# A change to a kernel

A Trainium2 kernel in raw Bass. Each change is traced through the code before it is run; then its result is given, and at the end why.

## The inputs

From the reference program:

~~~python
kernel_name = 'mk_sandwich_d2_jaxref_r8_ab87f9'
~~~

The reference program's inputs, by name, type and shape:

~~~text
L0_attn_hidden_states: float32 [2, 1024, 256]
L0_attn_W_qkv: float32 [256, 6144]
L0_attn_W_ab: float32 [256, 2080]
L0_attn_conv_w: float32 [6144, 4]
L0_attn_A_log: float32 [16]
L0_attn_dt_bias: float32 [16]
L0_attn_o_norm_w: float32 [128]
L0_attn_W_o: float32 [2048, 256]
L0_ffn_gate_w: int32 [1024, 256]
L0_ffn_gate_scale: float32 [1024]
L0_ffn_up_w: int32 [1024, 256]
L0_ffn_up_scale: float32 [1024]
L0_ffn_down_w: int32 [256, 1024]
L0_ffn_down_scale: float32 [256]
L1_attn_W_qkv: float32 [256, 768]
L1_attn_b_qkv: float32 [768]
L1_attn_W_dense: float32 [256, 256]
L1_attn_b_dense: float32 [256]
L1_ffn_w_router: float32 [256, 16]
L1_ffn_we1: float32 [16, 256, 128]
L1_ffn_we3: float32 [16, 256, 128]
L1_ffn_we2: float32 [16, 128, 256]
L1_ffn_ws1: float32 [256, 512]
L1_ffn_ws3: float32 [256, 512]
L1_ffn_ws2: float32 [512, 256]
~~~

## The kernel

This version passes the check below. Parts that the changes do not touch are left out, as marked.

~~~python
from contextlib import ExitStack
import numpy as np
import concourse.bass as bass
from concourse import mybir
F32 = mybir.dt.float32
BF16 = mybir.dt.bfloat16
I32 = mybir.dt.int32
ALU = mybir.AluOpType
ACT = mybir.ActivationFunctionType
AX = mybir.AxisListType
ds = bass.ds
P = 128
B, T, D = 2, 1024, 256
NC = T // P
# ... lines 15 to 31 left out
AH, AD = 16, 16
# ... lines 33 to 39 left out
class PerSlot:
    def __init__(self, sem, n, lead=1):
        self.sem, self.n, self.lead = sem, n, lead
    def after(self, s):
        return (s + self.lead + 1) * self.n
    def step(self, s, k):
        return (s + self.lead) * self.n + k
    def before(self, s):
        return (s + self.lead) * self.n
class Counter:
    def __init__(self, sem):
        self.sem, self.v = sem, 0
# ... lines 52 to 59 left out
    def sem(self, name, ctx=None):
        x = (ctx or self.ctx).enter_context(self.nc.semaphore(name))
        if ctx is not None:
            self.phase.append(x)
        return x
# ... lines 65 to 71 left out
def residual_and_norm(nc, tools, tag, bank, ident, half, X, Y, put, x_in=None, store=None, loads_ahead=None):
    DEPTH = 4
    AHEAD = 2
    with ExitStack() as ctx:
# ... lines 76 to 98 left out
        with nc.Block() as block:
# ... lines 100 to 112 left out
            def _(dve):
                if x_in is not None:
                    dve.wait_ge(x_loaded, 16 * B)
                if Y:
# ... lines 117 to 122 left out
                    nc.vector.tensor_scalar(rstd[:, :, :, 0], mv[:, :, :, 1], LN_EPS, None, ALU.add).then_inc(y_var, 1)
# ... lines 124 to 140 left out
                nc.vector.tensor_scalar(rstd2[:, :, :, 0], mv2[:, :, :, 1], LN_EPS, None, ALU.add).then_inc(x_var, 1)
# ... lines 142 to 149 left out
            def _(pool):
                if Y:
# ... lines 152 to 155 left out
                    for t in range(NC * B):
                        pool.wait_ge(y_normed, t + 1)
                        nc.gpsimd.tensor_tensor(X[:, t // B, t % B, :], X[:, t // B, t % B, :], yn[:, t // B, t % B, :],
                                                ALU.add).then_inc(x_added, 1)
# ... lines 160 to 188 left out
class BlockNorm:
# ... lines 190 to 201 left out
        sem = lambda name: tools.sem(tag + "_" + name, ctx)
# ... lines 203 to 206 left out
    def dve_stats_y(self, dve, n, made=None, quads=None):
# ... lines 208 to 218 left out
        nc.vector.tensor_scalar(self.rstd[:, 4 * n:4 * n + 4], self.mv[:, 4 * n:4 * n + 4, 1], LN_EPS, None, ALU.add).then_inc(self.y_var, 1)
# ... lines 220 to 228 left out
    def dve_stats_x(self, dve, n):
# ... lines 230 to 238 left out
        nc.vector.tensor_scalar(self.rstd2[:, 4 * n:4 * n + 4], self.mv2[:, 4 * n:4 * n + 4, 1], LN_EPS, None, ALU.add).then_inc(self.x_var, 1)
# ... lines 240 to 251 left out
    def pool_y(self, pool, n):
# ... lines 253 to 256 left out
        for j in range(4):
# ... lines 258 to 260 left out
            nc.gpsimd.tensor_tensor(self.X[:, c, b, :], self.X[:, c, b, :], self.yn[:, t % 2, :], ALU.add).then_inc(self.x_added, 1)
# ... lines 262 to 285 left out
def delta_rule(nc, tools, bank, cst, X, Xc, Acc, A_qkv, A_ab, A_conv, A_alog, A_dt, A_onorm, A_wo):
    ident, half, cumsum_mask, ones, ident16, causal16, level_masks = cst
    with ExitStack() as ctx:
        def sb(name, shape, dt=F32):
            return tools.sb("dr_" + name, shape, dt, ctx)
        def sem(name):
            return tools.sem("dr_" + name, ctx)
# ... lines 293 to 308 left out
        S = sb("S", [P, U, P])
# ... lines 310 to 330 left out
        with ExitStack() as ctx1, nc.Block() as block:
# ... lines 332 to 364 left out
            def _(pe):
                pe.wait_ge(ab_loaded, 64)
                for c in range(NC):
                    for b in range(B):
                        t = (c * B + b) * 2 * H
                        for k in range(KD):
                            last = nc.tensor.matmul(bank[0][:, t:t + 2 * H], Xc[:, c, k, b, HALO:CW], Wab[:, k, :],
                                                    start=(t == 0 and k == 0), stop=(k == KD - 1), skip_group_check=True)
# ... lines 373 to 404 left out
            def _(dve):
                nc.vector.tensor_tensor(sel[:], ident[:, 0:H], ident[:, H:2 * H], ALU.add).then_inc(sel_steps, 1)
                dve.wait_ge(sel_steps, 1)
                nc.vector.tensor_tensor(sel[:], sel[:], ident[:, 2 * H:3 * H], ALU.add).then_inc(sel_steps, 1)
# ... lines 409 to 415 left out
                nc.vector.tensor_tensor(z[:], ab[:, :, 0:H], dtb_all, ALU.add).then_inc(abs_steps, 1)
# ... lines 417 to 421 left out
                nc.vector.scalar_tensor_tensor(g_all[:], z[:], 0.0, absz[:], ALU.max, ALU.add).then_inc(g_steps, 1)
# ... lines 423 to 427 left out
                nc.vector.tensor_scalar(beta[:], beta[:], 1.0, None, ALU.add).then_inc(beta_steps, 1)
# ... lines 429 to 503 left out
        def per_slot(name, n, first):
            x = PerSlot(sem(name), n, lead=2)
            if first > -2:
                credited.append((x.sem, (first + 2) * n))
# ... lines 508 to 594 left out
        with nc.Block() as block:
            @block.sync
            def _(sp):
# ... lines 598 to 621 left out
                def inverse_to_memory(s):
                    sp.wait_ge(base_done.sem, base_done.step(s, 1))
# ... lines 624 to 636 left out
                def pair_of_heads(q, more):
                    for c in range(NC):
# ... lines 639 to 652 left out
                        if more and c == NC - 3:
                            for i in range(6):
                                sp.wait_ge(projected.sem, projected.step(s, i + 1))
                                settled()
                                sp.wait_ge(convolved.sem, convolved.step(s, i + 1))
# ... lines 658 to 671 left out
            def _(pool):
# ... lines 673 to 690 left out
                def base_case(s, first, last):
                    if first == 1:
                        pool.wait_ge(am_in.sem, am_in.before(s))
                        pool.wait_ge(x_out.sem, x_out.before(s))
                    for k in range(first, last):
                        n = BLK - 1 - k
                        prod = Dm[:, 0:k * n].rearrange("p (i j) -> p i j", j=n)
                        if k > 1:
                            pool.wait_ge(base_steps.sem, base_steps.step(s, 2 * (k - 1)))
# ... lines 700 to 702 left out
                        pool.wait_ge(base_steps.sem, base_steps.step(s, 2 * k - 1))
                        nc.gpsimd.tensor_tensor(Db[:, 0:k, k + 1:], Db[:, 0:k, k + 1:], prod, ALU.add).then_inc(base_steps.sem, 1)
                def base_out(s):
# ... lines 706 to 708 left out
                    pool.wait_ge(base_done.sem, base_done.step(s, 1))
# ... lines 710 to 738 left out
                def out_factors(s, c):
# ... lines 740 to 743 left out
                    pool.wait_ge(f_steps.sem, f_steps.step(s, 1))
                    nc.gpsimd.tensor_tensor(f2[:], f1[:], r, ALU.mult).then_inc(f_steps.sem, 1)
                    pool.wait_ge(f_steps.sem, f_steps.step(s, 2))
                    settled()
                    nc.gpsimd.tensor_scalar(f3[:], f2[:], 1.0 / DK, LN_EPS * DK, ALU.mult, ALU.add).then_inc(f_steps.sem, 1)
                    pool.wait_ge(f_steps.sem, f_steps.step(s, 3))
                    nc.gpsimd.tensor_tensor(f4[:], f3[:], half_u[:, 0:U], ALU.pow).then_inc(f_steps.sem, 1)
                    pool.wait_ge(f_steps.sem, f_steps.step(s, 4))
# ... lines 752 to 775 left out
            def _(act):
# ... lines 777 to 780 left out
                def first_tap(s, i, silu_done=None):
                    kind, hh = i // 2, i % 2
                    act.wait_ge(projected.sem, projected.step(s, i + 1))
# ... lines 784 to 787 left out
                def qk_to_silu(s, c):
                    act.wait_ge(convolved.sem, convolved.step(s - 1, 4))
# ... lines 790 to 846 left out
                def copy_level(s, c, l):
                    T, X = Tm[:, (c - 1) % 2], Xm[:, ring(c, -1)]
                    for gi in range(2):
                        act.wait_ge(tx_ready.sem, tx_ready.step(s, 2 * (l - FIRST) + gi + 1))
# ... lines 851 to 913 left out
            def _(dve):
                def convolve(s, i):
# ... lines 916 to 919 left out
                    for j in range(1, TAPS):
                        if j == 1:
                            dve.wait_ge(tapped.sem, tapped.step(s, i + 1))
                        else:
                            dve.wait_ge(taps.sem, taps.step(s, n + j - 1))
                        ins = nc.vector.scalar_tensor_tensor(out, src[:, :, j:j + P], cw[:, hh, kind, j:j + 1], out,
                                                             ALU.mult, ALU.add)
                        ins.then_inc((taps if j < TAPS - 1 else convolved).sem, 1)
                def right_sides(s, c):
# ... lines 929 to 931 left out
                    for u in range(U):
                        nc.vector.scalar_tensor_tensor(RHS[:, u, :], bank[5][:, u * P:(u + 1) * P], vecB[:, 0, u:u + 1],
                                                       Vn[:, ring(c, -2), u, :], ALU.mult, ALU.add).then_inc(rhs_ready.sem, 1)
# ... lines 935 to 955 left out
                def add_out(s, c):
                    dve.wait_ge(out_ready.sem, out_ready.after(s))
                    acc = Acc[:, (c - 2) % NC, :, :].rearrange("p b d -> p (b d)")
                    nc.vector.tensor_tensor(acc, acc, bank[7][:], ALU.add).then_inc(out_added.sem, 1)
                def copy_norms(s):
                    dve.wait_ge(ss_ready.sem, ss_ready.after(s))
                    dve.wait_ge(nk_ready.sem, nk_ready.before(s))
                    nc.vector.tensor_scalar(ss[:, U:2 * U], bank[3][:, ss_at], L2_EPS, None, ALU.add).then_inc(ss_copied.sem, 1)
                    dve.wait_ge(k_summed.sem, k_summed.after(s))
                    nc.vector.tensor_scalar(ss[:, 0:U], ssk[:], L2_EPS, None, ALU.add).then_inc(ss_copied.sem, 1)
# ... lines 966 to 971 left out
                def make_am(s, c):
# ... lines 973 to 975 left out
                    for u in range(U):
                        dve.wait_ge(kq_ready.sem, kq_ready.step(s, u // 2 + 1))
# ... lines 978 to 982 left out
                def mask_level(s, l):
                    for gi in range(2):
                        dve.wait_ge(at_ready.sem, at_ready.step(s, 2 * (l - FIRST) + gi + 1))
# ... lines 986 to 1037 left out
            def _(pe):
                def project(s, c, i, W_wait=None):
# ... lines 1040 to 1042 left out
                    if i == 0 and c > -2:
                        pe.wait_ge(convolved.sem, convolved.step(s - 1, 5))
                    elif i == 1 and c > -2:
                        pe.wait_ge(convolved.sem, convolved.before(s))
                    elif i > 1:
                        pe.wait_ge(convolved.sem, convolved.step(s, i - 1))
# ... lines 1049 to 1052 left out
                def project_gate(s, c, front, W_wait=None):
# ... lines 1054 to 1056 left out
                    for b in range(B):
                        for k in range(KD):
                            last = nc.tensor.matmul(bank[4][:, b * 2 * P:(b + 1) * 2 * P], Xc[:, (c - 2) % NC, k, b, HALO:CW],
                                                    Wg[:, k, :, :], start=(b == 0 and k == 0), stop=(k == KD - 1),
                                                    skip_group_check=True)
# ... lines 1062 to 1066 left out
                def sum_decays(s, c, hp):
                    pe.wait_ge(k_copied.sem, k_copied.after(s))
                    nc.tensor.matmul(bank[7][:], ident16[:], causal16[:], start=True, stop=False, skip_group_check=True)
                    for hh in range(2):
                        last = nc.tensor.matmul(bank[7][:].rearrange("p (b h n) -> p b h n", b=B, h=2)[:, :, hh, :],
                                                Sel[:, ds(2 * hp + hh, 1), :].rearrange("p a n -> p (a n)"),
                                                GT[:, (c + 1) % NC, :].rearrange("p (b n) -> p b n", b=B),
                                                start=False, stop=True, skip_group_check=True)
# ... lines 1075 to 1087 left out
                def sum_squares(s):
                    pe.wait_ge(q_squared.sem, q_squared.after(s))
                    pe.wait_ge(ss_copied.sem, ss_copied.before(s))
                    for u in range(U):
                        at = ss_at.start + u
                        last = nc.tensor.matmul(bank[3][:, at:at + 1], Qsq[:, u, :], ones[:, 0:1], start=True, stop=True)
# ... lines 1094 to 1127 left out
                def output(s, W_wait=None):
# ... lines 1129 to 1131 left out
                    for b in range(B):
                        for hh in range(2):
                            last = nc.tensor.matmul(bank[7][:, b * D:(b + 1) * D], ZT[:, 2 * b + hh, :], Wo[:, hh, :],
                                                    start=(b == 0 and hh == 0), stop=(hh == 1), skip_group_check=True)
# ... lines 1136 to 1138 left out
                def multiply_at(s, c, l):
                    A, T = AM[:, ring(c, -1), :, 0, :], Tm[:, (c - 1) % 2]
# ... lines 1141 to 1144 left out
                    for gi in range(2):
# ... lines 1146 to 1148 left out
                        if l > FIRST:
                            pe.wait_ge(tx_copied.sem, tx_copied.step(s, 2 * (l - FIRST - 1) + gi + 1))
                            settled()
                        for u in range(2):
# ... lines 1153 to 1157 left out
                            elif l == 5:
                                for r in (0, 64):
                                    last = nc.tensor.matmul(b[r + 32:r + 64, u * 32:(u + 1) * 32], A[r:r + 32, v, r + 32:r + 64],
                                                            T[r:r + 32, v, r:r + 32], start=True, stop=True, tile_position=(r, r + 32))
                            else:
                                last = nc.tensor.matmul(b[64:P, u * 64:(u + 1) * 64], A[0:64, v, 64:P], T[0:64, v, 0:64],
                                                        start=True, stop=True, tile_position=(0, 64))
                        last.then_inc(at_ready.sem, 1)
                def multiply_tx(s, c, l):
                    x = Xm[:, ring(c, -1)]
                    for gi in range(2):
                        b = bank[2 + gi]
                        pe.wait_ge(masked.sem, masked.step(s, 2 * (l - FIRST) + gi + 1))
                        if l > FIRST:
                            settled()
                        for u in range(2):
# ... lines 1174 to 1181 left out
                            elif l == 5:
                                nc.tensor.matmul(b[32:64, 128 + u * 32:128 + (u + 1) * 32], x[32:64, v, 32:64], W5[32:64, v, :],
                                                 start=True, stop=True, tile_position=(32, 32))
                                for r in (0, 64):
                                    last = nc.tensor.matmul(b[r:r + 32, 256 + u * 32:256 + (u + 1) * 32], W5[r + 32:r + 64, v, :],
                                                            x[r + 32:r + 64, v, r + 32:r + 64], start=True, stop=True,
                                                            tile_position=(r + 32, r))
                            else:
                                last = nc.tensor.matmul(b[0:64, 256 + u * 64:256 + (u + 1) * 64], W6[64:P, v, :], x[64:P, v, 64:P],
                                                        start=True, stop=True, tile_position=(64, 0))
# ... lines 1192 to 1245 left out
class FfnWeights:
# ... lines 1247 to 1275 left out
    def convert(self, engine, act, i):
        act.wait_ge(self.piece_loaded[i], 16)
        engine.tensor_scalar(self.Wf[:, i // 2, (i % 2) * FI:(i % 2 + 1) * FI], self.Wi[:, i % self.DEPTH, :], -128.0, None,
                             ALU.add).then_inc(self.made, 1)
class AttentionWeights:
    LOADED = 16 * (2 * KD + 3)
    def __init__(self, tools, ctx, first, A_wq, A_bq, A_cs, A_wv, A_bv):
        self.A = A_wq, A_bq, A_cs, A_wv, A_bv
        self.QP = tools.sb("at_QP", [P, 3, 2, KD, B, T], BF16, ctx)
        self.Wq = tools.sb("at_Wq", [P, KD, 4, D], F32, first)
        self.Wv = tools.sb("at_Wv", [P, KD, D], F32, first)
        self.bq = tools.sb("at_bq", [P, 4, KD], F32, first)
        self.cs = tools.sb("at_cs", [P, 2, T], F32, first)
        self.bv = tools.sb("at_bv", [P, D], F32, first)
        self.loaded = tools.sem("at_w_loaded", first)
# ... lines 1291 to 1298 left out
def ffn_to_queries(nc, tools, bank, ident, half, X, XT, Yt, sums, ffn, att, experts):
    IT = FI // P
    with ExitStack() as ctx:
        def sb(name, shape, dt=F32):
            return tools.sb("fq_" + name, shape, dt, ctx)
        def sem(name):
            return tools.sem("fq_" + name, ctx)
# ... lines 1306 to 1337 left out
        with nc.Block() as block:
# ... lines 1339 to 1486 left out
            def _(dve):
# ... lines 1488 to 1499 left out
                def rotate(n, i):
# ... lines 1501 to 1505 left out
                    for part, dst in ((0, QF), (1, Qs)):
                        tab = cs[:, part, n * 2 * P:(n + 1) * 2 * P].rearrange("p (a n) -> p a n", a=1).broadcast_to([P, B, 2 * P])
                        last = nc.vector.scalar_tensor_tensor(per_batch(dst[:, i % 2, :]), per_batch(bank[p + part][:]),
                                                              bq[:, 2 * a + part, m:m + 1], tab, ALU.add, ALU.mult)
                    last.then_inc(rotated, 1)
                    dve.wait_ge(rotated, k + 1)
                    nc.vector.tensor_tensor(QF[:, i % 2, :], QF[:, i % 2, :], Qs[:, i % 2, :], ALU.add).then_inc(summed, 1)
# ... lines 1513 to 1522 left out
                def add_values(n):
                    for j in range(4):
                        c, b = tile(n, j)
                        dve.wait_ge(v_ready, 4 * n + j + 1)
                        nc.vector.tensor_tensor(Yt[:, c, b, :], bank[4 + j % 2][:, 0:D], bv[:], ALU.add).then_inc(v_added, 1)
# ... lines 1528 to 1572 left out
                    if more:
                        n1.dve_apply_y(dve, r + 1)
                    take_rest(r - 1, 1)
                    rotate(r - 1, 2)
                    take_lo(r - 1, 1)
                    gated(r, 7)
                    if more:
                        n1.dve_stats_x(dve, r + 1)
                    take_rest(r - 1, 2)
                    rotate(r - 1, 3)
                    take_lo(r - 1, 2)
                    add_values(r - 1)
                    take_rest(r - 1, 3)
                    if more:
                        n1.dve_norm_x(dve, r + 1, n2.transposed, 4 * (r - 1) + 2)
                    take_lo(r - 1, 3)
                    scale_y(r)
                last = NBLK - 1
                n2.dve_stats_y(dve, last, y_scaled)
                n2.dve_apply_y(dve, last)
                n2.dve_stats_x(dve, last)
                n2.dve_norm_x(dve, last)
                for i in range(4):
                    rotate(last, i)
                    if i > 0:
                        take_lo(last, i - 1)
                    take_rest(last, i)
                add_values(last)
                take_lo(last, 3)
            @block.gpsimd
            def _(pool):
                n1.pool_y(pool, 0)
                n1.pool_x(pool, 0)
                n1.pool_y(pool, 1)
                n1.pool_x(pool, 1)
                for r in range(1, NBLK):
                    n2.pool_y(pool, r - 1)
                    n2.pool_x(pool, r - 1)
                    if r + 1 < NBLK:
                        n1.pool_y(pool, r + 1)
                        n1.pool_x(pool, r + 1)
                n2.pool_y(pool, NBLK - 1)
                n2.pool_x(pool, NBLK - 1)
        tools.clear()
def attend(nc, tools, PS, bank, ident16, causal16, diag16, XT, Yt, sums, weights):
    with ExitStack() as ctx:
        def sb(name, shape, dt=F32):
            return tools.sb("at_" + name, shape, dt, ctx)
        def sem(name):
            return tools.sem("at_" + name)
        TERMS = ((0, 0), (0, 1), (1, 0), (1, 1), (0, 2), (2, 0))
        MR = 3
        ROWS = MR + len(TERMS) * AD
        RQ = 3
        STRIP = 32
        QP = weights.QP
        V = Yt[:].rearrange("p c b (h d) -> p c b h d", d=AD)
        qs = sb("qs", [ROWS, RQ, B, T], BF16)
        ks = sb("ks", [ROWS, RQ, B, T], BF16)
        zrow = sb("zrow", [MR, T], BF16)
        mx = sb("mx", [P, B, NC])
        mrest = sb("mrest", [P, B, NC])
        mp = sb("mp", [P, MR, B, NC], BF16)
        Vu = sb("Vu", [P, 2, B, NC, STRIP])
        OT = sb("OT", [B * STRIP, 2, T])
        first = [kt * NC - kt * (kt - 1) // 2 for kt in range(4)] + [0, 26, 29, 31]
        PT = sb("PT", [P, B, 32, P])
        AOT = XT[:].rearrange("p k (b t) -> p k b t", b=B)
        pieces = [(kt, i, 4 - i % 4) for kt in range(NC) for i in sorted({kt} | {j for j in range(0, NC, 4) if j > kt})]
        NPC = len(pieces)
        heads_loaded = [sem(f"heads_loaded{i}") for i in range(RQ)]
        LOADS = B + 2 * len(TERMS)
        rows_set = sem("rows_set")
        scored = PerSlot(sem("scored"), B * NC, lead=0)
        maxed = PerSlot(sem("maxed"), B * NC, lead=0)
        max_split = PerSlot(sem("max_split"), 4, lead=0)
        max_turned = PerSlot(sem("max_turned"), 1, lead=0)
        max_copied = [PerSlot(sem(f"max_copied{b}"), 1, lead=0) for b in range(B)]
        scored_t = PerSlot(sem("scored_t"), B * NPC, lead=0)
        exped = PerSlot(sem("exped"), B * NPC, lead=0)
# ... lines 1653 to 1658 stand in the diff
            @block.sync
            def _(sp):
                def load_head(h):
                    loaded = heads_loaded[h % RQ]
                    if h >= RQ:
                        sp.wait_ge(scored_t.sem, scored_t.after(h - RQ))
                    r = (h % 8) * AD
                    for n, parts in enumerate(TERMS):
                        at = MR + n * AD
                        for a, dst in enumerate((qs, ks)):
                            sp.dma_start(dst[at:at + AD, h % RQ, :, :], QP[r:r + AD, parts[a], a, h // 8, :, :]).then_inc(loaded, 16)
                    if h == 0:
                        sp.wait_ge(rows_set, 1)
                    for b in range(B):
                        sp.dma_start(qs[0:MR, h % RQ, b, :], zrow[:]).then_inc(loaded, 16)
                def store_head(h):
                    out = stored[h % 2]
                    sp.wait_ge(kept.sem, kept.after(h))
                    r = (h % 8) * AD
                    for b in range(B):
                        o = b * STRIP
                        sp.dma_start(AOT[r:r + AD, h // 8, b, :], OT[o:o + AD, h % 2, :]).then_inc(out.sem, 16)
                        sp.dma_start(sums[r:r + AD, h // 8, b, :], OT[o + AD:o + 2 * AD, h % 2, :]).then_inc(out.sem, 16)
                for h in range(AH):
                    load_head(h)
                    if h >= RQ + 1:
                        store_head(h - RQ - 1)
                for h in range(AH - RQ - 1, AH):
                    store_head(h)
                for i in range(2):
                    sp.wait_ge(stored[i].sem, stored[i].after(AH // 2 - 1))
            @block.gpsimd
            def _(pool):
                nc.gpsimd.memset(zrow[:], 0.0).then_inc(rows_set, 1)
                nc.gpsimd.memset(ks[0:MR, 0, :, :], 1.0).then_inc(rows_set, 1)
                nc.gpsimd.memset(ks[0:MR, 1:RQ, :, :], 1.0).then_inc(rows_set, 1)
                nc.gpsimd.memset(Vu[:, :, :, :, AD:], 1.0).then_inc(rows_set, 1)
                for h in range(AH):
                    if h >= 2:
                        pool.wait_ge(pv_ready.sem, pv_ready.after(h - 2))
                    nc.gpsimd.tensor_copy(Vu[:, h % 2, :, :, 0:AD], V[:, :, :, h, :].rearrange("p c b d -> p b c d")).then_inc(v_staged.sem, 1)
            @block.tensor
            def _(pe):
                def score(s, i):
                    if i == 0:
                        pe.wait_ge(heads_loaded[s % RQ], 16 * LOADS * (s // RQ + 1))
                    for b in range(B):
                        if i == 0 and s > 0:
                            pe.wait_ge(max_copied[b].sem, max_copied[b].after(s - 1))
                        if i > 0:
                            pe.wait_ge(maxed.sem, maxed.step(s, B * (i - 1) + b + 1))
                        for g4 in range(i // 4 + 1):
                            cols = min(4, i + 1 - g4 * 4) * P
                            diag = g4 == i // 4
                            bk = bank[2 * b + g4]
                            last = nc.tensor.matmul(bk[:, 0:cols], qs[:, s % RQ, b, i * P:(i + 1) * P],
                                                    ks[:, s % RQ, b, g4 * 4 * P:g4 * 4 * P + cols], start=True, stop=not diag,
                                                    skip_group_check=True)
                            if diag:
                                last = nc.tensor.matmul(bk[:, cols - P:cols], ident16[:], diag16[:], start=False, stop=True,
                                                        skip_group_check=True)
                        last.then_inc(scored.sem, 1)
                def turn_max(s):
                    pe.wait_ge(max_split.sem, max_split.after(s))
                    for b in range(B):
                        for i in range(NC):
                            last = nc.tensor.matmul(bank[2 * b + i // 4][0:MR, (i % 4) * P:(i % 4 + 1) * P], mp[:, :, b, i], ident16[:],
                                                    start=True, stop=True)
                    last.then_inc(max_turned.sem, 1)
                def score_t(s, n):
                    kt, i, tiles = pieces[n]
                    for b in range(B):
                        if n == 0:
                            pe.wait_ge(max_copied[b].sem, max_copied[b].after(s))
                            if s > 0:
                                pe.wait_ge(exped.sem, exped.step(s - 1, B * (NPC - 1) + b + 1))
                        else:
                            pe.wait_ge(exped.sem, exped.step(s, B * (n - 1) + b + 1))
                        bk = bank[4 + b]
                        diag = i == kt
                        last = nc.tensor.matmul(bk[:, 0:tiles * P], ks[:, s % RQ, b, kt * P:(kt + 1) * P],
                                                qs[:, s % RQ, b, i * P:(i + tiles) * P], start=True, stop=not diag,
                                                skip_group_check=True)
                        if diag:
# ... lines 1743 to 1764 stand in the diff
                    score(0, i)
                turn_max(0)
                for s in range(AH):
                    before, more = s > 0, s + 1 < AH
                    score_t(s, 0)
# ... lines 1770 to 1782 stand in the diff
                    score_t(s, 4)
                    if before:
                        pv(s - 1, 7)
                    score_t(s, 5)
                    if more:
                        score(s + 1, 3)
                    score_t(s, 6)
                    if more:
                        score(s + 1, 4)
# ... lines 1792 to 1814 stand in the diff
                    for n, (kt, i, tiles) in enumerate(pieces):
                        at = first[kt] + i - kt
                        for b in range(B):
                            act.wait_ge(scored_t.sem, scored_t.step(s, B * n + b + 1))
                            nc.scalar.activation(PT[:, b, at:at + tiles, :], bank[4 + b][:, 0:tiles * P].rearrange("p (a n) -> p a n", n=P),
                                                 ACT.Exp, scale=AD ** -0.5).then_inc(exped.sem, 1)
                def copy_max(s, b):
                    act.wait_ge(max_turned.sem, max_turned.after(s))
                    nc.scalar.activation(qs[0:MR, s % RQ, b, :], PS[0:MR, 2 * b:2 * b + 2, :].rearrange("p a n -> p (a n)"), ACT.Copy
                                         ).then_inc(max_copied[b].sem, 1)
                copy_max(0, 1)
                for s in range(AH):
                    exps(s)
                    if s + 1 < AH:
                        copy_max(s + 1, 1)
            @block.vector
            def _(dve):
                def row_max(s, i):
                    for b in range(B):
                        dve.wait_ge(scored.sem, scored.step(s, B * i + b + 1))
                        nc.vector.reduce_max(mx[:, b, i:i + 1], PS[:, 2 * b:2 * b + 2, :].rearrange("p a n -> p (a n)")[:, 0:(i + 1) * P],
                                             axis=AX.X).then_inc(maxed.sem, 1)
                def split_max(s):
                    dve.wait_ge(maxed.sem, maxed.after(s))
                    if s > 0:
                        dve.wait_ge(max_turned.sem, max_turned.after(s - 1))
                    nc.vector.tensor_scalar(mp[:, 0], mx[:], -1.0, None, ALU.mult).then_inc(max_split.sem, 1)
                    dve.wait_ge(max_split.sem, max_split.step(s, 1))
                    nc.vector.scalar_tensor_tensor(mrest[:], mx[:], -1.0, mp[:, 0], ALU.mult, ALU.subtract).then_inc(max_split.sem, 1)
                    dve.wait_ge(max_split.sem, max_split.step(s, 2))
                    nc.vector.tensor_copy(mp[:, 1], mrest[:]).then_inc(max_split.sem, 1)
                    dve.wait_ge(max_split.sem, max_split.step(s, 3))
                    nc.vector.tensor_tensor(mp[:, 2], mrest[:], mp[:, 1], ALU.subtract).then_inc(max_split.sem, 1)
                def copy_max(s, b):
                    dve.wait_ge(max_turned.sem, max_turned.after(s))
                    nc.vector.tensor_copy(qs[0:MR, s % RQ, b, :], PS[0:MR, 2 * b:2 * b + 2, :].rearrange("p a n -> p (a n)")
                                          ).then_inc(max_copied[b].sem, 1)
                def keep_out(s):
# ... lines 1853 to 1859 stand in the diff
                        dve.wait_ge(stored[i].sem, stored[i].after(3))
                    nc.vector.reciprocal(sums[part], sums[part]).then_inc(inverted, 1)
                    dve.wait_ge(inverted, b + 1)
                    nc.vector.tensor_tensor(AOT[part], AOT[part], sums[part], ALU.mult)
                for i in range(NC):
                    row_max(0, i)
                split_max(0)
                copy_max(0, 0)
                for s in range(AH):
                    more = s + 1 < AH
                    for i in range(NC):
                        if more:
                            row_max(s + 1, i)
                        if i == 2 and s > 0:
                            keep_out(s - 1)
                    if s in (11, 12):
                        divide_first(s - 11)
                    if more:
                        split_max(s + 1)
                        copy_max(s + 1, 0)
                keep_out(AH - 1)
class ExpertWeights:
    NE = NSH + E
    GROUP = 4
    def __init__(self, tools, ctx, A_wr, A_tri, A_w1, A_w3, A_w2, A_wd, A_bd):
        self.A = A_wr, A_tri, A_w1, A_w3, A_w2, A_wd, A_bd
        self.first = [tools.sb(f"ex_W{i}_shared", [P, KD, NSH, EH], F32, ctx) for i in (1, 3)]
        self.first.append(tools.sb("ex_W2_shared", [P, NSH, D], F32, ctx))
        self.Wr = tools.sb("ex_Wr", [P, KD, E], F32, ctx)
        self.tri = tools.sb("ex_tri", [P, E, E], F32, ctx)
        self.Wdn = tools.sb("at_Wdn", [P, KD, D], F32, ctx)
        self.bd = tools.sb("at_bd", [P, D], F32, ctx)
        self.shared_loaded = tools.sem("ex_shared_loaded")
        self.group_loaded = [tools.sem(f"ex_group{i}_loaded") for i in range(E // self.GROUP)]
    def load_part(self, sp, tiles, lo, hi, loaded):
        A_wr, A_tri, A_w1, A_w3, A_w2, A_wd, A_bd = self.A
        for tile_, A_w in ((tiles[0], A_w1), (tiles[1], A_w3)):
            for k in range(KD):
                sp.dma_start(tile_[:, k], A_w[lo:hi, k * P:(k + 1) * P, :].rearrange("e p h -> p e h")).then_inc(loaded, 16)
        sp.dma_start(tiles[2], A_w2[lo:hi].rearrange("e p d -> p e d")).then_inc(loaded, 16)
    def load_shared(self, sp):
        A_wr, A_tri, A_w1, A_w3, A_w2, A_wd, A_bd = self.A
        for k in range(KD):
            sp.dma_start(self.Wdn[:, k, :], A_wd[k * P:(k + 1) * P, :]).then_inc(self.shared_loaded, 16)
        sp.dma_start(self.bd[:], A_bd.partition_broadcast(P)).then_inc(self.shared_loaded, 16)
        sp.dma_start(self.Wr[:], A_wr.rearrange("(k p) e -> p k e", p=P)).then_inc(self.shared_loaded, 16)
        sp.dma_start(self.tri[:].rearrange("p e f -> p (e f)"), A_tri.partition_broadcast(P)).then_inc(self.shared_loaded, 16)
        self.load_part(sp, [w[:] for w in self.first], 0, NSH, self.shared_loaded)
    SHARED = 16 * (KD + 3 + 2 * KD + 1)
    def room(self, tools, ctx):
        self.rest = [tools.sb(f"ex_W{i}", [P, KD, E, EH], F32, ctx) for i in (1, 3)] + [tools.sb("ex_W2", [P, E, D], F32, ctx)]
    def load_group(self, sp, g):
        lo, hi = g * self.GROUP, (g + 1) * self.GROUP
        self.load_part(sp, [self.rest[0][:, :, lo:hi, :], self.rest[1][:, :, lo:hi, :], self.rest[2][:, lo:hi, :]], NSH + lo, NSH + hi,
                       self.group_loaded[g])
    GROUP_LOADED = 16 * (2 * KD + 1)
    def up(self, i, k, e):
        return self.first[i][:, k, e, :] if e < NSH else self.rest[i][:, k, e - NSH, :]
    def down(self, e):
        return self.first[2][:, e, :] if e < NSH else self.rest[2][:, e - NSH, :]
def dense_to_output(nc, tools, bank, ident, half, X, XT, Yt, sums, out, weights):
    NE = weights.NE
    TE = 4 * E
    RING_CW = 4
    with ExitStack() as ctx:
        def sb(name, shape, dt=F32):
            return tools.sb("do_" + name, shape, dt, ctx)
        def sem(name):
            return tools.sem("do_" + name)
        weights.room(tools, ctx)
        sg = sb("sg", [P, 2, 4 * P])
        gT = sb("gT", [P, 2, 4 * P])
        cwB = sb("cwB", [P, RING_CW, 4 * P])
        lgT = sb("lgT", [E, 4 * P])
        mx = sb("mx", [P, 4, 1])
        pr = sb("pr", [P, 4, E])
        den = sb("den", [P, 4, 1])
        above = sb("above", [P, 4, E, E])
        equal = sb("equal", [P, 4, E, E])
        rank = sb("rank", [P, 4, E, 1])
# ... lines 1940 to 1958 left out
        exped = sem("exped")
# ... lines 1960 to 1973 left out
        with nc.Block() as block:
# ... lines 1975 to 2003 left out
            def _(pe):
# ... lines 2005 to 2051 left out
                def down(n, e):
# ... lines 2053 to 2056 left out
                    for j in range(4):
                        last = nc.tensor.matmul(bank[4 + j // 2][:, (j % 2) * D:(j % 2 + 1) * D], gT[:, e % 2, j * P:(j + 1) * P],
                                                weights.down(e), start=(e == 0 and j % 2 == 0), stop=(e == NE - 1), skip_group_check=True)
# ... lines 2060 to 2084 left out
            def _(act):
# ... lines 2086 to 2094 left out
                def exp_router(n):
                    act.wait_ge(steps, 9 * n + 2)
                    nc.scalar.activation(pr[:], pr[:], ACT.Exp).then_inc(exped, 1)
# ... lines 2098 to 2126 left out
            def _(dve):
# ... lines 2128 to 2132 left out
                def add_bias(n):
                    for j in range(4):
                        c, b = tile(n, j)
                        dve.wait_ge(d_ready, 4 * n + j + 1)
                        nc.vector.tensor_tensor(Yt[:, c, b, :], bank[6 + j % 2][:, 0:D], weights.bd[:], ALU.add).then_inc(d_added, 1)
# ... lines 2138 to 2147 left out
                def route_probs(n):
                    dve.wait_ge(exped, n + 1)
                    nc.vector.tensor_reduce(den[:, :, 0], pr[:], AX.X, ALU.add).then_inc(steps, 1)
# ... lines 2151 to 2162 left out
                def route_ties(n):
# ... lines 2164 to 2168 left out
                    nc.vector.tensor_tensor(above[:], above[:], equal[:], ALU.add).then_inc(steps, 1)
                def route_weights(n):
                    dve.wait_ge(steps, 9 * n + 8)
                    nc.vector.tensor_reduce(rank[:, :, :, 0], above[:], AX.X, ALU.add).then_inc(steps, 1)
# ... lines 2173 to 2178 left out
                    w(nc.vector.tensor_reduce(den[:, :, 0], cw[:], AX.X, ALU.add), 3)
# ... lines 2180 to 2217 left out
                for n in range(NBLK):
                    more = n + 1 < NBLK
                    for e in range(2 if n == 0 else 0, NE):
# ... lines 2221 to 2225 left out
                        if not more:
                            continue
# ... lines 2228 to 2268 left out
def two_layers(nc, A, out):
    with ExitStack() as ctx:
        tools = Tools(nc, ctx)
        PS = ctx.enter_context(nc.psum_tensor("PS", [P, 8, 512], F32))
        bank = [PS[:, i, :] for i in range(8)]
# ... lines 2274 to 2287 left out
        with nc.Block() as block:
            @block.sync
            def _(sp):
                at = 0
                for t, n in ((ident, P), (cumsum_mask, P), (level_masks, 64 * (LEVELS - 1)), (causal, U * P)):
                    dst = t[:].rearrange("p a n -> p (a n)") if t is level_masks else t[:]
                    sp.dma_start(dst, A["masks"][:, at:at + n]).then_inc(consts_loaded, 16)
                    at += n if t is not cumsum_mask else 3 * P
# ... lines 2296 to 2324 left out
        with ExitStack() as c1:
# ... lines 2326 to 2328 left out
            with ExitStack() as c3:
                first = ExitStack()
                attention_weights = AttentionWeights(tools, c3, first, A["at_wq"], A["at_bq"], A["at_cs"], A["at_wv"], A["at_bv"])
                ffn_weights = FfnWeights(tools, first, A["gate_w"], A["gate_s"], A["up_w"], A["up_s"], A["down_w"], A["down_s"])
                ffn_to_queries(nc, tools, bank, ident, half, X, XT, Yt, sums, ffn_weights, attention_weights, expert_weights)
                first.close()
                attend(nc, tools, PS, bank, ident16, causal16, diag16, XT, Yt, sums, attention_weights)
            dense_to_output(nc, tools, bank, ident, half, X, XT, Yt, sums, out, expert_weights)
def constants():
    i = np.arange(P)
    r, c = i[:, None], i[None, :]
    parts = [r == c, r <= c]
    level0 = (r == c) | ((r // 2 == c // 2) & (r > c))
    parts += [level0, level0.T]
    for l in range(1, LEVELS):
        n = 1 << l
        first = i[(i // n) % 2 == 0]
        cc = first[None, :]
        parts.append((r == cc) | ((r // (2 * n) == cc // (2 * n)) & ((r // n) % 2 == 1)))
    masks = np.concatenate([p.astype(np.float32) for p in parts] + [np.where(r > c, np.float32(NEG), np.float32(0))] * U, axis=1)
# ... lines 2349 to 2358 left out
def lay_out(a):
# ... lines 2360 to 2363 left out
    w = a["L1_attn_W_qkv"].reshape(D, AH, 3, AD)
    bias = a["L1_attn_b_qkv"].reshape(AH, 3, AD)
    wq = np.stack([w[:, :, 0, :], w[:, :, 0, partner], w[:, :, 1, :], w[:, :, 1, partner]]).reshape(4, D, AH * AD)
    bq = np.stack([bias[:, 0, :], bias[:, 0, partner], bias[:, 1, :], bias[:, 1, partner]]).reshape(4, KD, P).transpose(2, 0, 1)
    quarters = lambda s: s.reshape(D, NSH, EH).transpose(1, 0, 2)
    return {
# ... lines 2370 to 2375 left out
        "at_wq": wq, "at_bq": bq, "at_cs": cs, "at_wv": w[:, :, 2, :].reshape(D, AH * AD), "at_bv": bias[:, 2, :].reshape(-1),
# ... lines 2377 to 2396 left out
~~~

## The check

Each version is built for the chip and then run in the instruction-level simulator with its race detector on. The run must end, and the outputs must be finite and agree with the reference within bounds. A version can fail by a data race, a semaphore race, a deadlock, NaN or inf, wrong values, a read of memory that it has not written, or a refusal by the build. The simulator fills memory that was never written with NaN and refuses most reads of bytes that still belong to an earlier tile. The race detector takes semaphore waits and drains, with what follows from them, as order. Queue order serves between TensorE's matmuls and transposes, except in the row-tile case below; on another engine it does not order a compute instruction's write after an earlier compute instruction's read, whatever the distance. It also counts as data races, when nothing orders them, two engines on one PSUM bank and 32-partition quadrant, reads included; two matmuls from different row tiles of one tiling mode into one bank and quadrant; and two Pool instructions in which different Q7 cores both read or both write the same 16 partitions, the cores being counted from each operand's start partition. A wait on an engine's compute instruction covers its earlier compute instructions. Most reads of SBUF or PSUM bytes last written under another tensor's name are refused, padding included.

## Change 1, to the kernel above

~~~diff
--- before.py
+++ after.py
@@ -1653,6 +1653,7 @@
         pv_ready = PerSlot(sem("pv_ready"), 1, lead=0)
         v_staged = PerSlot(sem("v_staged"), 1, lead=0)
         kept = PerSlot(sem("kept"), 1, lead=0)
+        even_kept = PerSlot(sem("even_kept"), 1, lead=0)
         stored = [PerSlot(sem(f"stored{i}"), 2 * B * 16, lead=0) for i in range(2)]
         inverted = sem("inverted")
         with nc.Block() as block:
@@ -1743,22 +1744,27 @@
                             last = nc.tensor.matmul(bk[:, 0:P], ident16[:], causal16[:, 0:P], start=False, stop=True,
                                                     skip_group_check=True)
                         last.then_inc(scored_t.sem, 1)
-                def pv(s, kt):
-                    if kt == 0:
+                def pv(s, *kts):
+                    if 0 in kts:
                         pe.wait_ge(v_staged.sem, v_staged.after(s))
                         if s > 0:
                             pe.wait_ge(kept.sem, kept.after(s - 1))
-                    for n, (k, i, tiles) in enumerate(pieces):
-                        if k != kt:
-                            continue
-                        at = first[kt] + i - kt
-                        for b in range(B):
-                            pe.wait_ge(exped.sem, exped.step(s, B * n + b + 1))
-                            last = nc.tensor.matmul(bank[6 + i // 4][b * STRIP:(b + 1) * STRIP, (i % 4) * P:(i % 4 + tiles) * P],
-                                                    Vu[:, s % 2, b, kt, :], PT[:, b, at:at + tiles, :].rearrange("p a n -> p (a n)"),
-                                                    start=(kt == 0), stop=(i + tiles == kt // 4 * 4 + 4 and kt % 4 == 3),
-                                                    skip_group_check=True, tile_position=(0, b * STRIP))
-                    if kt == NC - 1:
+                    for g4 in range(2):
+                        for kt in kts:
+                            for n, (k, i, tiles) in enumerate(pieces):
+                                if k != kt or i // 4 != g4:
+                                    continue
+                                parts = [(i, tiles, kt % 2)] if kt != 4 else [(4, 2, 0), (6, 2, 1)]
+                                for b in range(B):
+                                    pe.wait_ge(exped.sem, exped.step(s, B * n + b + 1))
+                                    for i0, m, side in parts:
+                                        at = first[kt] + i0 - kt
+                                        o = (side * B + b) * STRIP
+                                        last = nc.tensor.matmul(bank[6 + g4][o:o + STRIP, (i0 % 4) * P:(i0 % 4 + m) * P],
+                                                                Vu[:, s % 2, b, kt, :], PT[:, b, at:at + m, :].rearrange("p a n -> p (a n)"),
+                                                                start=(kt < 2), stop=(i0 + m == 4 * g4 + 4 and kt % 4 > 1),
+                                                                skip_group_check=True, tile_position=(0, o))
+                    if NC - 1 in kts:
                         last.then_inc(pv_ready.sem, 1)
                 pe.wait_ge(rows_set, 4)
                 for i in range(NC):
@@ -1770,13 +1776,11 @@
                     if more:
                         score(s + 1, 0)
                     if before:
-                        pv(s - 1, 5)
+                        pv(s - 1, 5, 6)
                     score_t(s, 1)
                     if more:
                         score(s + 1, 1)
                     score_t(s, 2)
-                    if before:
-                        pv(s - 1, 6)
                     score_t(s, 3)
                     if more:
                         score(s + 1, 2)
@@ -1792,23 +1796,21 @@
                     score_t(s, 7)
                     if more:
                         score(s + 1, 5)
-                    pv(s, 0)
+                    pv(s, 0, 1)
                     score_t(s, 8)
                     if more:
                         score(s + 1, 6)
-                    pv(s, 1)
                     score_t(s, 9)
                     if more:
                         score(s + 1, 7)
-                    pv(s, 2)
                     score_t(s, 10)
-                    pv(s, 3)
+                    pv(s, 2, 3)
                     score_t(s, 11)
                     if more:
                         turn_max(s + 1)
                     pv(s, 4)
-                for kt in range(5, NC):
-                    pv(AH - 1, kt)
+                pv(AH - 1, 5, 6)
+                pv(AH - 1, 7)
             @block.scalar
             def _(act):
                 def exps(s):
@@ -1853,7 +1855,10 @@
                     dve.wait_ge(pv_ready.sem, pv_ready.after(s))
                     if s >= 2:
                         dve.wait_ge(stored[s % 2].sem, stored[s % 2].after(s // 2 - 1))
-                    nc.vector.tensor_copy(OT[:, s % 2, :], PS[0:B * STRIP, 6:8, :].rearrange("p a n -> p (a n)")).then_inc(kept.sem, 1)
+                    even, odd = [PS[o:o + B * STRIP, 6:8, :].rearrange("p a n -> p (a n)") for o in (0, B * STRIP)]
+                    nc.vector.tensor_copy(OT[:, s % 2, :], even).then_inc(even_kept.sem, 1)
+                    dve.wait_ge(even_kept.sem, even_kept.after(s))
+                    nc.vector.tensor_tensor(OT[:, s % 2, P:], OT[:, s % 2, P:], odd[:, P:], ALU.add).then_inc(kept.sem, 1)
                 def divide_first(b):
                     part = (slice(None), 0, b, slice(0, 2 * P))
                     for i in range(2):
~~~

### Trace

1. The hunks in order.
- Names: adds semaphore `even_kept` with n=1, lead=0.
- `pv`: takes several kts, loops g4 outside, puts output at partitions `(side * B + b) * STRIP` of bank 6 + g4, splits kt 4 in two, and changes start and stop.
- PE schedule: pv(s-1, 5, 6) replaces 5 and the later 6; pv(s, 0, 1) follows `score_t(s, 7)`; pv(s, 2, 3) follows `score_t(s, 10)`; the tail is pv(15, 5, 6) then pv(15, 7).
- `keep_out`: a copy of partitions 0-63, a wait, then an add of partitions 64-127, columns 128 on.

2. Pieces. For n = 0..11, (kt, i, tiles) is (0,0,4), (0,4,4), (1,1,3), (1,4,4), (2,2,2), (2,4,4), (3,3,1), (3,4,4), (4,4,4), (5,5,3), (6,6,2), (7,7,1). `first` is 0, 8, 15, 21, 0, 26, 29, 31. So kt 4 reuses PT slots 0-3 of piece 0; every other piece has its own slots.

3. Does each query tile still get every key tile exactly once?
- Bank 6: side 0 holds kt 0 (columns 0-511) and kt 2 (256-511); side 1 holds kt 1 (128-511) and kt 3 (384-511). Tile 3 gets 0 and 2 from one side, 1 and 3 from the other. Tile 0 gets kt 0 only, which is right for causal order.
- Bank 7: side 0 holds kt 0 and 2 on 0-511, kt 4 on 0-255, kt 6 on 256-511. Side 1 holds kt 1 and 3 on 0-511, kt 4 on 256-511, kt 5 on 128-511, kt 7 on 384-511. Tile 4 gets 0, 2, 4 and 1, 3. Tile 7 gets 0, 2, 6 and 1, 3, 4, 5, 7.
- The slots for kt 4 are at = 0 and 2 with m = 2, matching the exp output at slots 0-3.
The sums are complete, with no term doubled.

4. Written bits. `start=(kt < 2)` gives kt 0 a start in quadrants 0 and 1, and kt 1 a start in quadrants 2 and 3, once per bank and head. The Trainium skill's PSUM page limits the clear to the bank and the quadrants written, so kt 1's start leaves side 0 alone. The start matmuls precede every later kt in that quadrant. All later columns (kt 3 at 384-511, kt 5 at 128-511) lie inside what kt 0 or kt 1 set. They add rather than overwrite.

5. Stop flags. Is `stop=(i0 + m == 4 * g4 + 4 and kt % 4 > 1)` early? In bank 7, kt 2 and kt 3 give 8 == 8 and stop is true, although kt 4 to 7 still add there. The old formula gave False there, since kt // 4 * 4 + 4 is 4. The same PSUM page states that last_mm acts like flag 0 and leaves the bits set. `skip_group_check=True` stands on these matmuls. The early stop changes no value.

6. Is anything read on side 1 that was never written? Quadrants 2 and 3 of bank 6, columns 0-127, get no write from this phase. The add reads `odd[:, P:]`, flat columns 128-1023: bank 6 from 128 (kt 1) and all of bank 7 (kt 1). The copy of `even` covers 0-1023, all from kt 0. The hole is never read.

7. PE operands. The stationary operand is Vu [128, 32] and the moving one at most [128, 512]. The output is 32 partitions at o = 0, 32, 64 or 96, with tile_position (0, o), which agrees with the output's start partition. All use row position 0 with K = 128, so no two row tiles meet in a bank. Different column tiles fall in different quadrants.

8. DVE operands. The add has in0 and the output in SBUF OT, partitions 0-63, and in1 in PSUM, partitions 64-127, each [64, 896] fp32. That is one PSUM input and one SBUF input, so the rule on two SBUF inputs in different quadrants does not apply. Output and in0 are the same addresses, element for element. The operands are legal.

9. Order inside `keep_out`. The copy raises `even_kept` to s + 1 and the wait asks for s + 1: head 0 gives 1, head 7 gives 8, head 15 gives 16. The read after write on OT is closed. `kept` rises once, on the add. `store_head` waits `kept.after(h)`, so it sees the sum. Reuse of the slot by head s + 2 waits `stored`, whose DMAs follow `kept` of head s, so the add's read and write are covered.

10. PSUM against PE. The add reads quadrants 2 and 3. Before it comes `pv_ready.after(s)`, raised by the last matmul of pv(s, 7), which completes after the earlier ones. After it, pv(s + 1, 0, 1) waits `kept.after(s)`, because `0 in kts` holds. That wait is on the add, which is later than the copy on DVE. The next start on side 1 sits in that same call, behind the wait. Scores use banks 0-5, so no other engine touches 6 and 7 meanwhile.

11. PT reuse. Exp n = 8 writes slots 0-3 after `scored_t` of n = 8; on PE, pv(s, 0, 1) is before `score_t(s, 8)`, so its reads are complete. Exp n = 0 of head s + 1 follows pv(s, 4), issued before `score_t(s + 1, 0)`. Slots 8-14 and 15-25 are read by the (0, 1) and (2, 3) calls of head s, before head s + 1 scores. Slots 26-30 are read by pv(s, 5, 6), before `score_t(s + 1, 1)`, and exps 9 and 10 come later. Slot 31 is read after `score_t(s + 1, 4)` and before n = 11. No write overtakes a read.

12. Could the moved calls deadlock?
- pv(s, 0, 1) needs exps up to n = 3, whose scores precede it (n = 7 is issued).
- pv(s, 2, 3) needs n = 7, after `score_t` 10. pv(s, 4) needs n = 8, after 11.
- pv(s-1, 5, 6) needs n = 10 of the old head, whose scores are all issued, and `score_t(s, 0)` has already waited for its n = 11.
- `keep_out(s - 1)` follows row_max(s + 1, 2), whose score precedes pv(s-1, 7), and DVE takes row_max 3 afterwards. The `kept` wait comes after `score(s + 1, 5)`, and the DVE can reach that score's predecessors.
- For s = 15 no scores remain; the tail calls need exps 9 to 11 only, and `keep_out(15)` waits for 16.
No cycle forms.

13. Remaining places. Vu slots are released by `pv_ready` of h - 2, still raised on kt 7 alone. `last` in pv(s, 7) is assigned in g4 = 1. One semaphore is added; the total of the kernel is not printed. No SBUF is added.

14. The riskiest new access is the DVE read of quadrants 2 and 3 with its in-place add. It is closed by `pv_ready.after(s)`, `even_kept.after(s)` and the next head's `kept.after(s - 1)`. The early stop changes nothing. The forecast is that the version passes; what doubt remains is in the semaphore total and builder checks that are not printed.

Verdict before the run: it passes the check (chance of passing: 90 in 100).

### Result

The version passed the check. It also gave the right result on a Trainium2 chip.

## Why change 1 passed

A near version failed with a data race:

~~~text
RaceCondition: Single-core race (core 0)
READ(at_PT) without proper synchronization with prior op WRITE(at_PT) which is Activation instruction #3020, but this READ is only synchronized with Activation instructions through #3019.
Prior Instruction I-12207 : ACT Activation wait:S[at_scored_t]>=17 out=[dt.float32@at_PT_set:[[8192, 128], [1, 512]]] in=[dt.float32@PS_set+2048:[[4096, 128], [1, 512]], 0, 0.25, 0] func=ActivationFunctionType.Exp  update:S[at_exped]++1
[cut]
~~~

From that version to this one:

~~~diff
--- before.py
+++ after.py
@@ -1797,8 +1797,8 @@
                     if more:
                         score(s + 1, 5)
+                    pv(s, 0, 1)
                     score_t(s, 8)
                     if more:
                         score(s + 1, 6)
-                    pv(s, 0, 1)
                     score_t(s, 9)
                     if more:
~~~

The tightest place is the reuse of slots 0-3 of `PT`. `first` is 0 for both kt 0 and kt 4, so exp n = 8 overwrites what exp n = 0 wrote and the kt 0 matmuls still have to read. For batch 0, exp n = 8 waits `scored_t.step(s, B * n + b + 1)`, which is 17 for head 0.

In the passing version `pv(s, 0, 1)` is issued before `score_t(s, 8)`. The increment that carries `scored_t` to 17 is on a later TensorE matmul. The code's wait, with the check's rules that TensorE instructions keep queue order and that a wait covers earlier instructions, puts the reads before the write.

The near version issues `score_t(s, 8)` and `score(s + 1, 6)` first. The activation may then start while the kt 0 reads are outstanding. The message names that write: wait `>=17`, output at the start of `at_PT`, input at `PS_set+2048`, which is bank 4. The reader is not named. It is likely a kt 0 matmul of batch 0, since the wait of `score_t(0, 8)` for batch 1 is `exped` 16, which fits "only synchronized with Activation instructions through #3019". Its wait for n = 0 asks only for 1.

The new add is closed separately by `pv_ready.after(s)`, `even_kept.after(s)` and the next head's `kept.after(s - 1)`.

The trace in hindsight. The forecast was right. Step 11 decided it: "on PE, pv(s, 0, 1) is before `score_t(s, 8)`, so its reads are complete" is the order that the near version gives up. Step 11 does not spell out slots 4-7, but pv(s, 0, 1) reads them and only n = 1 of the next head rewrites them.

Step 13 left the semaphore total open and step 14 the unprinted builder checks; the build and run settle both. The right result on the chip agrees with steps 4 and 5 on the start per quadrant and the early stop.

To carry over. When matmul calls are grouped or moved past score calls, find each buffer slot that two pieces share, and check that the last read of the old piece is issued before the matmul whose semaphore releases the activation that rewrites it.
